# A change to a kernel

A Trainium2 kernel in raw Bass. Each change is traced through the code before it is run; then its result is given, and at the end why.

## The inputs

From the reference program:

~~~python
kernel_name = 'mk_decoder_postln_d2_seqx_r8_2ffb65'
~~~

The reference program's inputs, by name, type and shape:

~~~text
x: float32 [2, 256, 512]
ctx_4096: float32 [2, 512, 512]
mask_1x1xSxS2_ff0: float32 [1, 1, 256, 512]
L0_attn_wq: float32 [4096, 512]
L0_attn_wk: float32 [1024, 512]
L0_attn_wv: float32 [1024, 512]
L0_attn_wo: float32 [512, 4096]
L0_xattn_x1_scale: float32 [1]
L0_xattn_x1_zp: float32 [1]
L0_xattn_x2_scale: float32 [1]
L0_xattn_x2_zp: float32 [1]
L0_ffn_W_res: float32 [16, 512]
L0_ffn_W_pre: float32 [4, 512]
L0_ffn_W_post: float32 [4, 512]
L0_ffn_H_res_base: float32 [4, 4]
L0_ffn_H_pre_base: float32 [4]
L0_ffn_H_post_base: float32 [4]
L0_ffn_gate: float32 [1]
L0_ffn_W_branch: float32 [128, 128]
L1_attn_Wq: float32 [4096, 512]
L1_attn_Wk: float32 [1024, 512]
L1_attn_Wv: float32 [1024, 512]
L1_attn_Wo: float32 [512, 4096]
L1_attn_Wg: float32 [4096, 512]
L1_attn_Win: float32 [32, 512]
L1_attn_dt_bias: float32 [32]
L1_attn_A_log_bias: float32 [32]
L1_attn_gnorm_w: float32 [128]
L1_xattn_Wq: float32 [4096, 512]
L1_xattn_Wk: float32 [1024, 512]
L1_xattn_Wv: float32 [1024, 512]
L1_xattn_Wo: float32 [512, 4096]
L1_xattn_q_norm_w: float32 [128]
L1_xattn_k_norm_w: float32 [128]
L1_ffn_weight: float32 [512, 512]
L1_ffn_bias: float32 [512]
L1_ffn_lora_A: float32 [3, 16, 512]
L1_ffn_lora_B: float32 [3, 512, 16]
L1_ffn_lora_start_indices: int32 [4]
~~~

## The kernel

This version passes the check below. Parts that the changes do not touch are left out, as marked.

~~~python
from contextlib import ExitStack
import math
import concourse.bass as bass
from concourse import mybir
F32 = mybir.dt.float32
F32R = mybir.dt.float32r
BF16 = mybir.dt.bfloat16
I32 = mybir.dt.int32
ALU = mybir.AluOpType
ACT = mybir.ActivationFunctionType
AX = mybir.AxisListType
P = 128
B, L, D = 2, 256, 512
T = B * L
NT = T // P
KC = D // P
C = 512
CT = C // P
HD = 128
NG, GH = 8, 4
STEPS = GH * B
# ... lines 22 to 25 left out
SINK_BLOCK = 10
TAU = 0.1
STREAMS = 4
LORA, RANK = 3, 16
ROUND = 12582912.0
def decoder_kernel(nc, a, out):
    sems = {}
    with ExitStack() as ctx:
# ... lines 34 to 37 left out
        def over(name, shape, host, skip=0):
            return nc.alloc_sbuf_tensor_at(name, shape, F32R, offset=address[host] + skip)
        def sem(name):
            if name not in sems:
                sems[name] = ctx.enter_context(nc.semaphore(name))
            return sems[name]
        def due(value):
            return not isinstance(value, int) or value > 0
        x = sb("x", [P, NT, D])
        xT = sb("xT", [P, KC, T])
        wq = [sb(f"wq{i}", [P, KC, GH * HD]) for i in range(2)]
        wkv = [sb(f"wkv{i}", [P, KC, 2 * HD]) for i in range(2)]
        wo = [sb(f"wo{i}", [P, GH, D]) for i in range(2)]
        wg = [sb(f"wg{i}", [P, KC, GH * HD]) for i in range(2)]
# ... lines 52 to 54 left out
        attT = [sb(f"attT{i}", [P, GH, T]) for i in range(2)]
# ... lines 56 to 59 left out
        ident = sb("ident", [P, P])
# ... lines 61 to 70 left out
        half = sb("half", [P, NT])
        bank = [ctx.enter_context(nc.psum_tensor(f"bank{i}", [P, 512], F32)) for i in range(8)]
        q2 = sb("q2", [P, B * CT, D])
# ... lines 74 to 76 left out
        gate = sb("gate", [P, 4])
# ... lines 78 to 88 left out
        cols = sb("cols", [P, 10, NG * GH])
        gc = [sb(f"gc{i}", [P, 10, GH]) for i in range(2)]
        win = sb("win", [P, KC, NG * GH])
        hvec = sb("hvec", [NG * GH, 6])
        lower = sb("lower", [P, P])
        ones = sb("ones", [P, P])
        dvec = sb("dvec", [P, 4])
        yss = [sb(f"yss{i}", [P, 3, GH]) for i in range(2)]
        amask = sb("amask", [P, 2, C])
# ... lines 98 to 101 left out
        low = sb("low", [64, T])
# ... lines 103 to 105 left out
        sig = [sb(f"sig{i}", [P, GH * HD]) for i in range(2)]
        ysq = sb("ysq", [P, 2, GH * HD], BF16)
        def groups(engine, body, count=NG):
            for g in range(2):
                body(g, g)
            with engine.Fori(1, count // 2) as i:
                for p in range(2):
                    body(2 * i + p, p)
        def piped_groups(engine, body):
            for g in range(2):
                body(g, g, False)
            with engine.Fori(1, NG // 2 - 1) as i:
                for p in range(2):
                    body(2 * i + p, p, False)
            for g in range(NG - 2, NG):
                body(g, g % 2, g == NG - 1)
# ... lines 122 to 146 left out
        def product(eng, dst, lhs, rhs, start, stop):
            (a_high, a_low), (b_high, b_low) = lhs, rhs
            eng.matmul(dst, a_high, b_high, start=start, stop=False)
            eng.matmul(dst, a_low, b_high, start=False, stop=False)
            return eng.matmul(dst, a_high, b_low, start=False, stop=stop)
        def split(pool, high, low, t, ready):
            one = ones[:, 0:1].broadcast_to([P, t.shape[2]])
            for c in range(t.shape[1]):
                last = pool.tensor_tensor(high[:, c, :], t[:, c, :], one, ALU.mult)
            last.then_inc(sem("split"), 1)
            pool.wait_ge(sem("split"), ready - 1)
            for c in range(t.shape[1]):
                last = pool.tensor_tensor(low[:, c, :], t[:, c, :], high[:, c, :].bitcast(F32), ALU.subtract)
            last.then_inc(sem("split"), 1)
        def project_split(eng, dst, w, cols, rhs, done):
            for c in range(KC):
                last = product(eng, dst, (w[0][:, c, cols], w[1][:, c, cols]), (rhs[0][c][:, :], rhs[1][c][:, :]),
                               c == 0, c == KC - 1)
            last.then_inc(sem(done), 1)
        def out_split(eng, l, dst, t, heads, w):
            cols = slice(t * P, (t + 1) * P)
            for h in heads:
                last = product(eng, dst[:, :], (att_high[:, h, cols], att_low[:, h, cols]),
                               (w[0][:, h, :], w[1][:, h, :]), h == 0, h == GH - 1)
            if heads[-1] == GH - 1:
                last.then_inc(sem(f"{l}_out"), 1)
        def project(eng, dst, w, cols, rhs, done=None):
            for c in range(KC):
                last = eng.matmul(dst, w[:, c, cols], rhs[:, c, :], start=(c == 0), stop=(c == KC - 1))
            if done:
                last.then_inc(sem(done), 1)
        def out_mm(eng, l, p, dst, t, heads, cnt=None):
            for h in heads:
                last = eng.matmul(dst[:, :], attT[p][:, h, t * P:(t + 1) * P], wo[p][:, h, :],
                                  start=(h == 0), stop=(h == GH - 1))
            if heads[-1] == GH - 1:
                last.then_inc(sem(f"{l}_out"), 1)
# ... lines 184 to 189 left out
        def load_group(sp, l, g, p, extra=(), before=()):
            for name, per in before:
                sp.wait_ge(sem(name), per * (NG - 1 + g))
            for name, dst, src, used, per in (("wkv", wkv, a[f"{l}_wkv"], "kvdone", 1),
                                              ("wq", wq, a[f"{l}_wq"], "proj", 5), *extra,
                                              ("wo", wo, a[f"{l}_wo"], "out", 4)):
                if due(per * (g - 1)):
                    sp.wait_ge(sem(f"{l}_{used}"), per * (g - 1))
                sp.dma_start(dst[p][:, :, :], src[bass.ds(g, 1)].rearrange("a p c n -> (a p) c n"))\
                  .then_inc(sem(f"{l}_{name}{p}"), 16)
        att_high = over("att_high", [P, GH, T], "attT0")
        att_low = over("att_low", [P, GH, T], "attT1")
        wq_high = [over(f"wq_high{i}", [P, KC, GH * HD], f"wg{i}") for i in range(2)]
        wq_low = [over(f"wq_low{i}", [P, KC, GH * HD], f"wq{i}") for i in range(2)]
        wo_low = [over(f"wo_low{i}", [P, GH, D], f"wo{i}") for i in range(2)]
        l0_wo_high = over("l0_wo_high", [P, GH, D], "wg1")
        l0_wk = [over(f"l0_wk{i}", [P, KC, HD], f"kT{i}", T * 4) for i in range(2)]
        l0_xT = ([over(f"l0_xT_high{c}", [P, T], host, at) for c, (host, at) in
# ... lines 208 to 214 left out
        L0_SPLIT = 46
        def l0_tensor(pe):
# ... lines 217 to 219 left out
                pe.wait_ge(sem("split"), l0_wk_ready(n))
# ... lines 221 to 223 left out
            def value(n, p):
# ... lines 225 to 227 left out
                for t in range(NT):
                    for c in range(KC):
                        last = pe.matmul(bank[2][:, t * P:(t + 1) * P], xT[:, c, t * P:(t + 1) * P],
                                         wkv[p][:, c, HD:2 * HD], start=(c == 0), stop=(c == KC - 1))
# ... lines 232 to 238 stand in the diff
                    pe.wait_ge(sem("l0_unproj"), 5 * n + h)
                project_split(pe, bank[(h + 1) % 2][:, :], (wq_high[0], wq_low[p]),
                              slice(h * HD, (h + 1) * HD), l0_xT, "l0_proj")
            def body(g, p, last):
# ... lines 243 to 257 left out
                def turn_probs(s):
# ... lines 259 to 262 left out
                    src = prob[s % 2][:, 0, :]
                    for at in (0, P, 2 * P):
                        done = pe.transpose(dst[:, at:at + P], src[:, at:at + P], ident[:, :])
# ... lines 266 to 272 left out
                        pe.wait_ge(sem("att_low"), 8 * g + s - 1)
# ... lines 274 to 308 left out
                pe.wait_ge(sem("split"), l0_wo_ready(g, last))
                pe.wait_ge(sem("l0_scaled"), 8 * g + 8)
                pe.wait_ge(sem("att_low"), 8 * g + 6)
# ... lines 312 to 314 left out
                pe.wait_ge(sem("att_low"), 8 * g + 8)
                out_split(pe, "l0", bank[3], 0, [3], w)
                out_split(pe, "l0", bank[4], 1, [3], w)
# ... lines 318 to 324 stand in the diff
                query(0, 0, h)
            pe.wait_ge(sem("ld_const"), 6 * 16)
            piped_groups(nc.tensor, body)
        def l0_scalar(act):
            def value(n, p):
                act.wait_ge(sem("l0_kvdone"), n + 1)
# ... lines 331 to 334 left out
            def body(g, p, last):
                def exps(s):
# ... lines 337 to 339 left out
                    for n, (at, to) in enumerate(((0, P), (P, 3 * P))):
                        done = act.activation(prob[s % 2][:, 0, at:to], logit[s % 2][:, 0, at:to], ACT.Exp,
# ... lines 342 to 367 left out
                    act.wait_ge(sem("l0_out"), 4 * g)
# ... lines 369 to 383 left out
                pair(turned, 3)
# ... lines 385 to 394 stand in the diff
                rope_psum_copies(act, "l0", 0, h + 1, bank[(h + 1) % 2])
            piped_groups(nc.scalar, body)
        def l0_gpsimd(pool):
            def split_keys(n, p, ready):
                if due(8 * (n - p) + 16):
                    pool.wait_ge(sem(f"l0_wkv{p}"), 8 * (n - p) + 16)
                if due(5 * (n - 1) + 1):
                    pool.wait_ge(sem("l0_proj"), 5 * (n - 1) + 1)
                split(pool, l0_wk[0], l0_wk[1], wkv[p][:, :, 0:HD], ready)
            def body(g, p, last):
# ... lines 405 to 409 left out
                        pool.wait_ge(sem("l0_proj"), 5 * n)
# ... lines 411 to 414 left out
                    pool.wait_ge(sem("l0_out"), 4 * g)
# ... lines 416 to 431 left out
        def l0_vector(dve):
            def body(g, p, last):
# ... lines 434 to 452 left out
                def rest(s):
                    h, b = s // B, s % B
                    dve.wait_ge(sem("l0_headed"), 8 * g + s + 1)
                    at = (slice(None), h, slice(b * L, (b + 1) * L))
                    dve.tensor_tensor(att_low[at], bank[7 if s % 2 == 0 else 2][:, 0:L],
                                      att_high[at].bitcast(F32), ALU.subtract).then_inc(sem("att_low"), 1)
# ... lines 459 to 494 left out
                quantise(3)
# ... lines 496 to 508 stand in the diff
                rope_sum(dve, "l0", 0, h + 1, qT[0][:, h, :])
# ... lines 510 to 512 left out
            dve.tensor_scalar(gate[:, 1:2], gate[:, 0:1], -1.0, 80.0, ALU.mult, ALU.min).then_inc(sem("quant"), 1)
            piped_groups(nc.vector, body)
        TURN_BANKS = [5, 6, 7, 2]
        def ln_vector(dve, n, after=None):
# ... lines 517 to 531 left out
            pool.wait_ge(sem("half"), 1)
# ... lines 533 to 539 left out
                last.then_inc(sem("ln_turn"), 1)
        def ln_split(dve, n):
            for t in range(NT):
                dve.wait_ge(sem("ln_xT"), NT * n + t + 1)
# ... lines 544 to 550 stand in the diff
                dst = xT[:, :, t * P:(t + 1) * P] if high is None else high[:, :, t * P:(t + 1) * P]
                act.activation(dst,
                               bank[TURN_BANKS[t]][:, :].rearrange("p (c t) -> p c t", c=KC), ACT.Copy)\
                   .then_inc(sem("ln_xT"), 1)
        def fake_quant(eng, t, k, done, seen=0):
            s, z, r = quant[:, 2 * k:2 * k + 1], quant[:, 2 * k + 1:2 * k + 2], quant[:, 4 + k:5 + k]
            src, dst = t if isinstance(t, tuple) else (t, t)
# ... lines 558 to 564 left out
        def cross_vector(dve):
            q1 = attT[0]
            for t in range(NT):
                dve.wait_ge(sem("ln_xT"), t + 1)
                cols = slice(t * P, (t + 1) * P)
# ... lines 570 to 586 left out
                pe.wait_ge(sem("ln_xT"), NT * 1 + t + 1)
# ... lines 588 to 606 left out
        def step(dve, ins):
            tally[0] += 1
            ins.then_inc(sem("vector_step"), 1)
            dve.wait_ge(sem("vector_step"), tally[0])
# ... lines 611 to 712 left out
        def sink_rounds(eng, who, r0, n, h4=None, over_rows=None, over_cols=None):
# ... lines 714 to 766 left out
        def row(k):
            return qT[k // 4][0:NG * GH, k % 4, :]
# ... lines 769 to 771 left out
        def decay(b, blk):
# ... lines 773 to 792 stand in the diff
            act.activation(row(4), row(2), ACT.Ln).then_inc(sem("dt_scalar"), 1)
            act.wait_ge(sem("dt_vector"), 3)
            for b in range(B):
                last = act.activation(row(7)[:, b * L:b * L + P], row(6)[:, b * L:b * L + P], ACT.Exp, scale=-1.0,
# ... lines 797 to 809 stand in the diff
            dve.wait_ge(sem("dt_vector"), 2)
            step(dve, dve.scalar_tensor_tensor(row(3), row(2), -1.0, row(1), ALU.add, ALU.subtract))
            step(dve, dve.scalar_tensor_tensor(row(3), row(0), 0.0, row(3), ALU.max, ALU.subtract))
            dve.wait_ge(sem("dt_scalar"), 3)
# ... lines 814 to 820 left out
            dve.wait_ge(sem("dt_scalar"), 4)
            for b in range(B):
# ... lines 823 to 828 stand in the diff
                    sp.wait_ge(sem("l1_dexp"), 2 * (g - 1))
                src = a["g_rows"][bass.ds(GH * g, GH), b * L:(b + 1) * L]
                sp.dma_start(grow(b, p), src.unsqueeze(0).broadcast_to([P, GH, L])).then_inc(sem(f"l1_rows{b}{p}"), 16)
        def l1_tensor(pe):
            def body(g, p):
                turn = 8 * (g - p) + 16
# ... lines 835 to 841 stand in the diff
                    else:
# ... lines 843 to 850 stand in the diff
                        if due(6 * g + 3 * (b - 1) + n + 1):
# ... lines 852 to 855 left out
                def outputs(b):
                    pe.wait_ge(sem("l1_v"), g + 1)
                    for c in range(2):
                        n = 2 * b + c
                        pe.wait_ge(sem("l1_w"), 6 * g + 3 * b + (1 if c == 0 else 3))
                        if due(4 * g + n - 1):
                            pe.wait_ge(sem("l1_z"), 4 * g + n - 1)
                        for h in range(GH):
                            hs = slice(h * P, (h + 1) * P)
                            last = pe.matmul(bank[6 + c][:, hs], decay(b, c)[:, hs], v[p][:, 2 * b, :],
                                             start=True, stop=(c == 0))
                            if c:
                                last = pe.matmul(bank[6 + c][:, hs], decay(b, 2)[:, hs], v[p][:, 2 * b + 1, :],
                                                 start=False, stop=True)
# ... lines 870 to 900 stand in the diff
# ... lines 901 to 907 left out
# ... lines 908 to 927 stand in the diff
                        act.wait_ge(sem("l1_y"), 4 * (g - 1) + 2 * b + 2)
# ... lines 929 to 931 left out
                    act.activation(decay(b, 2), decay(b, 2), ACT.Exp).then_inc(sem("l1_dexp"), 1)
                def sigmoid(t):
                    s = sig[t % 2]
                    act.wait_ge(sem("l1_gclamp"), 4 * g + t + 1)
# ... lines 936 to 942 stand in the diff
                    act.activation(s[:, :], s[:, :], ACT.Exp, scale=-1.0).then_inc(sem("l1_sig"), 1)
                def squares(n):
                    act.wait_ge(sem("l1_y"), 4 * g + n + 1)
                    if due(4 * g + n - 1):
                        act.wait_ge(sem("l1_yrms"), 4 * g + n - 1)
                    for h in range(GH):
                        last = act.activation(ysq[:, n % 2, h * P:(h + 1) * P], bank[6 + n % 2][:, h * P:(h + 1) * P],
                                              ACT.Square, accum_out=yss[n % 2][:, 0, h:h + 1])
# ... lines 951 to 957 stand in the diff
                act.wait_ge(sem("l1_kvdone"), g + 1)
                if due(4 * (g - 1)):
                    act.wait_ge(sem("l1_y"), 4 * (g - 1))
                act.activation(v[p][:, 0:NT, :].rearrange("p a b -> p (a b)"), bank[2][:, :], ACT.Copy)\
                   .then_inc(sem("l1_v"), 1)
# ... lines 963 to 999 stand in the diff
                    dve.wait_ge(sem(f"l1_rows{b}{p}"), 8 * (g - p) + 16)
                    if due(4 * (g - 1) + 2 * b + 2):
                        dve.wait_ge(sem("l1_y"), 4 * (g - 1) + 2 * b + 2)
                    for c in range(2):
                        for h in range(GH):
                            last = dve.scalar_tensor_tensor(decay(b, 2 * c)[:, h * P:(h + 1) * P],
                                                            grow(b, p)[:, h, c * P:(c + 1) * P],
                                                            gc[p][:, 2 * b + c, h:h + 1], lower[:, :],
                                                            ALU.subtract, ALU.add)
# ... lines 1009 to 1017 stand in the diff
                    for n, col in enumerate((4 + 2 * b, 8 + b, 5 + 2 * b)):
# ... lines 1019 to 1025 left out
                def mean(n):
                    dve.wait_ge(sem("l1_ysq"), 4 * g + n + 1)
                    dve.tensor_scalar(yss[n % 2][:, 1, :], yss[n % 2][:, 0, :], 1.0 / HD, 1e-5,
                                      ALU.mult, ALU.add).then_inc(sem("l1_ymean"), 1)
# ... lines 1030 to 1041 stand in the diff
                dve.wait_ge(sem("l1_gc"), g + 1)
# ... lines 1043 to 1050 left out
                clamp(1)
# ... lines 1052 to 1066 stand in the diff
            dve.wait_ge(sem("rows_out"), 16)
            groups(nc.vector, body)
        KV_BANKS = [2, 7]
# ... lines 1070 to 1079 left out
                    sp.wait_ge(sem("kv_proj"), 4 * g + 4)
# ... lines 1081 to 1090 left out
        def kv_tensor(pe):
            def body(g, p):
                pe.wait_ge(sem(f"kv_w{p}"), 8 * (g - p) + 16)
                weights = kT[p][:, :].rearrange("p (c n) -> p c n", c=KC)
                for n in range(4):
                    if due(4 * g + n - 1):
                        pe.wait_ge(sem("kv_copied"), 4 * g + n - 1)
                    for i in range(2):
                        t = 2 * n + i
                        for c in range(KC):
                            last = pe.matmul(bank[KV_BANKS[n % 2]][:, i * 256:(i + 1) * 256],
                                             wg[t // CT][:, c, t % CT * P:(t % CT + 1) * P], weights[:, c, :],
                                             start=(c == 0), stop=(c == KC - 1))
                    last.then_inc(sem("kv_proj"), 1)
# ... lines 1105 to 1107 left out
        def kv_copy(act, unit):
            g, n = unit // 4, unit % 4
            p = g % 2
            act.wait_ge(sem("kv_proj"), unit + 1)
            if n == 0 and g >= 2:
                act.wait_ge(sem(f"kv_out{p}"), 32 * (g // 2))
            src = bank[KV_BANKS[n % 2]][:, :].rearrange("p (t c) -> p t c", t=2)
            for dst, at in ((logit, 0), (prob, HD)):
# ... lines 1116 to 1126 stand in the diff
        def x_load(sp, g, p, first=False):
            def source(name):
                return a[name][bass.ds(g, 1)]
            if first:
                sp.wait_ge(sem("l1_rope"), 5 * NG)
                sp.wait_ge(sem("l1_out"), 4 * (NG - 1 + g))
            if due(2 * (g - 1)):
                sp.wait_ge(sem("x_kturn"), 2 * (g - 1))
            for half_ in range(2):
                sp.dma_start(raw_keys(p, half_)[:, :],
                             source("kv_keys")[:, :, half_ * 512:(half_ + 1) * 512].rearrange("a p n -> (a p) n"))\
                  .then_inc(sem(f"x_keys{p}"), 16)
            if due(4 * (g - 1)):
                sp.wait_ge(sem("x_proj"), 4 * (g - 1))
            sp.dma_start(wq[p][:, :, :], source("x_wq").rearrange("a p c n -> (a p) c n"))\
              .then_inc(sem(f"x_wq{p}"), 16)
            if due(8 * (g - 1)):
                sp.wait_ge(sem("x_value"), 8 * (g - 1))
            sp.dma_start(flat(v[p]), source("kv_values").rearrange("a p n -> (a p) n")).then_inc(sem(f"x_values{p}"), 16)
            if due(4 * (g - 1)):
                sp.wait_ge(sem("x_out"), 4 * (g - 1))
            sp.dma_start(wo[p][:, :, :], source("x_wo").rearrange("a p c n -> (a p) c n"))\
              .then_inc(sem(f"x_wo{p}"), 16)
        def x_wo_ready(g, last_group=False):
            return X_SPLIT + 4 * g + (4 if last_group else 6)
        def x_wq_ready(n):
            return X_SPLIT + (2 if isinstance(n, int) and n == 0 else 4 * n)
        def x_tensor(pe):
            def query(n, p, h):
                if h == 0:
                    pe.wait_ge(sem("split"), x_wq_ready(n))
# ... lines 1158 to 1181 left out
            def body(g, p, last_group):
                n, turn = g + 1, 8 * (g - p) + 16
# ... lines 1184 to 1213 left out
                        pe.wait_ge(sem("att_low"), X_LOW + 8 * g + s - 1)
# ... lines 1215 to 1243 left out
                pe.wait_ge(sem("split"), x_wo_ready(g, last_group))
                pe.wait_ge(sem("x_scaled"), 16 * g + 16)
                pe.wait_ge(sem("att_low"), X_LOW + 8 * g + 6)
# ... lines 1247 to 1249 left out
                pe.wait_ge(sem("att_low"), X_LOW + 8 * g + 8)
# ... lines 1251 to 1341 left out
            pool.wait_ge(sem("l1_gate"), 4 * (NG - 1))
# ... lines 1343 to 1375 left out
            pool.wait_ge(sem("l1_gate"), 4 * NG)
# ... lines 1377 to 1426 left out
                                      ALU.subtract).then_inc(sem("att_low"), 1)
# ... lines 1428 to 1462 left out
                pe.wait_ge(sem("ln_xT"), NT * 5)
# ... lines 1464 to 1469 left out
                pe.wait_ge(sem("low"), 2)
# ... lines 1471 to 1485 left out
                                  sel[:, b:b + 1], None, ALU.mult).then_inc(sem("low"), 1)
# ... lines 1487 to 1492 left out
        def _(sp):
            sp.dma_start(ones[:, :], a["ones"]).then_inc(sem("ld_xT"), 16)
            sp.dma_start(xT[:, :, :], a["xT"]).then_inc(sem("ld_xT"), 16)
# ... lines 1496 to 1512 left out
            sp.wait_ge(sem("l0_score"), 8 * NG)
            sp.wait_ge(sem("l0_out"), 4 * NG)
            for b in range(B):
# ... lines 1516 to 1539 stand in the diff
            with nc.sync.Fori(1, NG // 2) as i:
                for p in range(2):
                    x_load(sp, 2 * i + p, p)
            sp.wait_ge(sem("x_proj"), 4 * (NG - 1))
            sp.dma_start(wq[0][:, :, :], a["ffn_w"]).then_inc(sem("ld_ffn"), 16)
            for dst, name in ((loraA[:, :, :], "loraA"), (loraB[:, :], "loraB"), (lim[:, :], "lim")):
                sp.dma_start(dst, a[name]).then_inc(sem("ld_ffn"), 16)
# ... lines 1547 to 1552 left out
        def _(act):
            act.preload_act_table_set("natural_log_exp_and_others")
            l0_scalar(act)
# ... lines 1556 to 1561 stand in the diff
            ln_scalar(act, 3, xT_high)
# ... lines 1563 to 1565 left out
        def _(pool):
            pool.memset(half[:, :], -0.5).then_inc(sem("half"), 1)
            l0_gpsimd(pool)
            ln_gpsimd(pool, 0)
# ... lines 1570 to 1575 stand in the diff
            ln_gpsimd(pool, 3)
            pool.memset(low[:, :], 1.0).then_inc(sem("low_ones"), 1)
# ... lines 1578 to 1581 left out
        def _(pe):
# ... lines 1583 to 1588 left out
            pe.wait_ge(sem("kv_copied"), 4 * NG)
            ln_tensor(pe, 2)
# ... lines 1591 to 1597 stand in the diff
        @block.vector
# ... lines 1599 to 1615 left out
def kernel(**inputs):
# ... lines 1617 to 1635 left out
    first = np.where(rows[:P, None] >= 107, key[None, :P], f32(1.0))
# ... lines 1637 to 1684 left out
    aps["g_rows"] = nc.dram_tensor("g_rows", (NG * GH, T), mb.dt.float32, kind="Internal").ap()
# ... lines 1686 to 1691 left out
~~~

## The check

Each version is built for the chip and then run in the instruction-level simulator with its race detector on. The run must end, and the outputs must be finite and agree with the reference within bounds. A version can fail by a data race, a semaphore race, a deadlock, NaN or inf, wrong values, a read of memory that it has not written, or a refusal by the build. The simulator fills memory that was never written with NaN and refuses most reads of bytes that still belong to an earlier tile. The race detector takes semaphore waits and drains, with what follows from them, as order. Queue order serves between TensorE's matmuls and transposes, except in the row-tile case below; on another engine it does not order a compute instruction's write after an earlier compute instruction's read, whatever the distance. It also counts as data races, when nothing orders them, two engines on one PSUM bank and 32-partition quadrant, reads included; two matmuls from different row tiles of one tiling mode into one bank and quadrant; and two Pool instructions in which different Q7 cores both read or both write the same 16 partitions, the cores being counted from each operand's start partition. A wait on an engine's compute instruction covers its earlier compute instructions. Most reads of SBUF or PSUM bytes last written under another tensor's name are refused, padding included.

## Change 1, to the kernel above

~~~diff
--- before.py
+++ after.py
@@ -232,7 +232,7 @@
                 last.then_inc(sem("l0_kvdone"), 1)
             def query(n, p, h):
                 if isinstance(n, int) and n == 0:
-                    pe.wait_ge(sem("xT_low"), 2 * KC)
+                    pe.wait_ge(sem("low_part"), 2 * KC)
                 else:
                     pe.wait_ge(sem("split"), 6 * n)
                 if due(5 * n + h):
@@ -318,7 +318,7 @@
                 pe.wait_ge(sem("l0_unproj"), 5 * (g + 2) if not last else 5 * NG)
                 out_split(pe, "l0", bank[1], 2, [0, 1, 2, 3], w)
                 out_split(pe, "l0", bank[0], 3, [0, 1, 2, 3], w)
-            pe.wait_ge(sem("xT_low"), KC)
+            pe.wait_ge(sem("low_part"), KC)
             key(0, 0)
             value(0, 0)
             for h in range(GH):
@@ -385,10 +385,10 @@
                 pair(headed, 3)
             act.wait_ge(sem("ld_xT"), 2 * 16)
             for c in range(KC):
-                act.activation(l0_xT[0][c][:, :], xT[:, c, :], ACT.Copy).then_inc(sem("first_high"), 1)
+                act.activation(l0_xT[0][c][:, :], xT[:, c, :], ACT.Copy).then_inc(sem("high_part"), 1)
             act.wait_ge(sem("l0_wq0"), 16)
             for c in range(KC):
-                act.activation(wq_high[0][:, c, :], wq[0][:, c, :], ACT.Copy).then_inc(sem("first_high"), 1)
+                act.activation(wq_high[0][:, c, :], wq[0][:, c, :], ACT.Copy).then_inc(sem("high_part"), 1)
             rope_psum_copies(act, "l0", 0, 0, bank[0])
             value(0, 0)
             for h in range(GH):
@@ -496,13 +496,13 @@
                 for t in range(NT):
                     residual_add(dve, "l0", g, t, bank[OUT_BANKS[t]])
             for c in range(KC):
-                dve.wait_ge(sem("first_high"), c + 1)
+                dve.wait_ge(sem("high_part"), c + 1)
                 dve.tensor_tensor(l0_xT[1][c][:, :], xT[:, c, :], l0_xT[0][c][:, :].bitcast(F32), ALU.subtract)\
-                   .then_inc(sem("xT_low"), 1)
+                   .then_inc(sem("low_part"), 1)
             for c in range(KC):
-                dve.wait_ge(sem("first_high"), KC + c + 1)
+                dve.wait_ge(sem("high_part"), KC + c + 1)
                 dve.tensor_tensor(wq_low[0][:, c, :], wq[0][:, c, :], wq_high[0][:, c, :].bitcast(F32),
-                                  ALU.subtract).then_inc(sem("xT_low"), 1)
+                                  ALU.subtract).then_inc(sem("low_part"), 1)
             dve.wait_ge(sem("ld_const"), 6 * 16)
             rope_sum(dve, "l0", 0, 0, kT[0][:, 0:T])
             for h in range(GH):
@@ -544,7 +544,7 @@
                 cols = slice(t * P, (t + 1) * P)
                 dve.tensor_tensor(xT_low[:, :, cols],
                                   bank[TURN_BANKS[t]][:, :].rearrange("p (c t) -> p c t", c=KC),
-                                  xT_high[:, :, cols].bitcast(F32), ALU.subtract).then_inc(sem("xT_low"), 1)
+                                  xT_high[:, :, cols].bitcast(F32), ALU.subtract).then_inc(sem("low_part"), 1)
         def ln_scalar(act, n, high=None):
             for t in range(NT):
                 act.wait_ge(sem("ln_turn"), NT * n + t + 1)
@@ -773,20 +773,52 @@
             flat = probT[b][:, :, :].rearrange("p a b -> p (a b)")
             return flat[:, blk * 512:(blk + 1) * 512] if blk < 2 else tmp[6 + b][:, :]
         L1_OUT = [1, 0, 3, 4]
+        xT_high = over("xT_high", [P, KC, T], "q2")
+        l1_xT = ([xT_high[:, c, :] for c in range(KC)],
+                 [over(f"l1_xT_low{c}", [P, T], host, T * 4)[:, :] for c, host in enumerate(("kT0", "kT1", "v0", "v1"))])
+        l1_wk = [over(f"l1_wk{i}", [P, KC, HD], "amask", i * C * 4) for i in range(2)]
+        l1_wq_high = over("l1_wq_high", [P, KC, GH * HD], "wq1")
+        l1_wg = [over(f"l1_wg_{part}", [P, KC, GH * HD], host) for part, host in (("high", "wg1"), ("low", "wg0"))]
+        l1_wo_high = over("l1_wo_high", [P, GH, D], "wo1")
+        L1_HIGH, L1_LOW, L1_ATT = 2 * KC, 2 * KC, STEPS * NG
+        def high_weights(act, high, t):
+            for c in range(KC):
+                last = act.activation(high[:, c, :], t[:, c, :], ACT.Copy)
+            last.then_inc(sem("high_part"), 1)
+        def low_weights(eng, done, high, low, t):
+            for c in range(KC):
+                last = eng.tensor_tensor(low[:, c, :], t[:, c, :], high[:, c, :].bitcast(F32), ALU.subtract)
+            last.then_inc(sem(done), 1)
+        def l1_wo_high_at(g):
+            return L1_HIGH + 2 + KC + 3 * g + 1
+        def l1_high_first(act):
+            act.wait_ge(sem("l1_wq0"), 16)
+            high_weights(act, l1_wq_high, wq[0])
+            act.wait_ge(sem("l1_wg0"), 16)
+            high_weights(act, l1_wg[0], wg[0])
+        def l1_split_keys(pool, n, p):
+            if due(8 * (n - p) + 16):
+                pool.wait_ge(sem(f"l1_wkv{p}"), 8 * (n - p) + 16)
+            if due(5 * (n - 1) + 1):
+                pool.wait_ge(sem("l1_proj"), 5 * (n - 1) + 1)
+            split(pool, l1_wk[0], l1_wk[1], wkv[p][:, :, 0:HD], L0_SPLIT + 4 * n + 2)
         def dt_tensor(pe):
             pe.wait_ge(sem("ld_l1"), 16 * 4)
             pe.wait_ge(sem("ln_xT"), NT * 3)
             for c in range(KC):
-                last = pe.matmul(bank[0][0:NG * GH, :], win[:, c, :], xT[:, c, :], start=(c == 0), stop=(c == KC - 1))
+                last = pe.matmul(bank[7][0:NG * GH, :], win[:, c, :], xT[:, c, :], start=(c == 0), stop=(c == KC - 1))
             last.then_inc(sem("dt"), 1)
+        def dt_turn(pe):
             pe.wait_ge(sem("dt_vector"), 4)
             for n in range(10):
                 src, at = ((row(6), n * P), (row(5), (n - 4) * P), (row(7), (n - 8) * L))[(n >= 4) + (n >= 8)]
-                last = pe.transpose(bank[1][:, n * 32:(n + 1) * 32], src[:, at:at + P], ident[0:32, 0:32])
+                last = pe.transpose(bank[5][:, n * 32:(n + 1) * 32], src[:, at:at + P], ident[0:32, 0:32])
             last.then_inc(sem("dt_turn"), 1)
         def dt_scalar(act):
             act.wait_ge(sem("ld_l1"), 16 * 4)
             act.activation(hvec[:, 2:3], hvec[:, 1:2], ACT.Exp).then_inc(sem("dt_scalar"), 1)
+            for c in range(KC):
+                act.activation(xT_high[:, c, :], xT[:, c, :], ACT.Copy).then_inc(sem("high_part"), 1)
             act.wait_ge(sem("dt_vector"), 1)
             act.activation(row(1), row(1), ACT.Exp).then_inc(sem("dt_scalar"), 1)
             act.wait_ge(sem("dt_vector"), 2)
@@ -797,13 +829,17 @@
                                       bias=row(6)[:, b * L + P - 1:b * L + P])
             last.then_inc(sem("dt_scalar"), 1)
             act.wait_ge(sem("dt_turn"), 1)
-            act.activation(cols[:, :, :].rearrange("p a b -> p (a b)"), bank[1][:, 0:320], ACT.Copy)\
+            act.activation(cols[:, :, :].rearrange("p a b -> p (a b)"), bank[5][:, 0:320], ACT.Copy)\
                .then_inc(sem("dt_scalar"), 1)
         def dt_vector(dve):
             dve.wait_ge(sem("dt_scalar"), 1)
             step(dve, dve.tensor_scalar(hvec[:, 3:4], hvec[:, 2:3], -1.0, None, ALU.mult))
+            for c in range(KC):
+                dve.wait_ge(sem("high_part"), L1_HIGH + 2 + c + 1)
+                dve.tensor_tensor(l1_xT[1][c], xT[:, c, :], l1_xT[0][c].bitcast(F32), ALU.subtract)\
+                   .then_inc(sem("low_part"), 1)
             dve.wait_ge(sem("dt"), 1)
-            step(dve, dve.tensor_scalar(row(0), bank[0][0:NG * GH, :], hvec[:, 0:1], None, ALU.add))
+            step(dve, dve.tensor_scalar(row(0), bank[7][0:NG * GH, :], hvec[:, 0:1], None, ALU.add))
             dve.scalar_tensor_tensor(row(1), row(0), -1.0, row(0), ALU.mult, ALU.min).then_inc(sem("dt_vector"), 1)
             dve.wait_ge(sem("dt_scalar"), 2)
             dve.tensor_scalar(row(2), row(1), 1.0, None, ALU.add).then_inc(sem("dt_vector"), 1)
@@ -823,6 +859,30 @@
                 last = dve.tensor_tensor(row(7)[:, b * L:b * L + P], row(7)[:, b * L:b * L + P],
                                          row(5)[:, b * L:b * L + P], ALU.mult)
             last.then_inc(sem("dt_vector"), 1)
+        def weights_of(name, g):
+            return a[name][bass.ds(g, 1)].rearrange("a p c n -> (a p) c n")
+        def l1_load_keys(sp, g, p):
+            if due(g - 1):
+                sp.wait_ge(sem("l1_kvdone"), g - 1)
+            sp.dma_start(wkv[p][:, :, :], weights_of("l1_wkv", g)).then_inc(sem(f"l1_wkv{p}"), 16)
+        def l1_load_queries(sp, g):
+            if due(5 * g):
+                sp.wait_ge(sem("l1_proj"), 5 * g)
+            sp.dma_start(wq[0][:, :, :], weights_of("l1_wq", g)).then_inc(sem("l1_wq0"), 16)
+        def l1_load_gates(sp, g):
+            if due(4 * g):
+                sp.wait_ge(sem("l1_gate"), 4 * g)
+            sp.dma_start(wg[0][:, :, :], weights_of("l1_wg", g)).then_inc(sem("l1_wg0"), 16)
+        def l1_load_outputs(sp, g):
+            if due(4 * g):
+                sp.wait_ge(sem("l1_out"), 4 * g)
+            sp.dma_start(wo[0][:, :, :], weights_of("l1_wo", g)).then_inc(sem("l1_wo0"), 16)
+        def l1_load_ahead(sp, g, p):
+            l1_load_keys(sp, g, p)
+            l1_load_rows(sp, g, p)
+            l1_load_queries(sp, g)
+            l1_load_gates(sp, g)
+            l1_load_outputs(sp, g)
         def l1_load_rows(sp, g, p):
             for b in range(B):
                 if due(2 * (g - 1)):
@@ -835,7 +895,8 @@
                 def q(h, waits):
                     if due(waits):
                         pe.wait_ge(sem("l1_unproj"), waits)
-                    project(pe, bank[(h + 1) % 2][:, :], wq[p], slice(h * HD, (h + 1) * HD), xT, "l1_proj")
+                    project_split(pe, bank[(h + 1) % 2][:, :], (l1_wq_high, wq_low[0]),
+                                  slice(h * HD, (h + 1) * HD), l1_xT, "l1_proj")
                 def gates(t):
                     if t < 2:
                         pe.wait_ge(sem("l1_unproj"), 5 * g + 4 + t)
@@ -843,8 +904,9 @@
                         if due(4 * g + t - 1):
                             pe.wait_ge(sem("l1_gclamp"), 4 * g + t - 1)
                     for c in range(KC):
-                        last = pe.matmul(bank[(t + 1) % 2][:, :], xT[:, c, t * P:(t + 1) * P], wg[p][:, c, :],
-                                         start=(c == 0), stop=(c == KC - 1))
+                        last = product(pe, bank[(t + 1) % 2][:, :],
+                                       [part[c][:, t * P:(t + 1) * P] for part in l1_xT],
+                                       [part[:, c, :] for part in l1_wg], c == 0, c == KC - 1)
                     last.then_inc(sem("l1_gate"), 1)
                 def scores(b):
                     for n, (kt, qt) in enumerate(((0, 0), (0, 1), (1, 1))):
@@ -870,31 +932,33 @@
                         last.then_inc(sem("l1_y"), 1)
                 def turn_z(n):
                     pe.wait_ge(sem("l1_z"), 4 * g + n + 1)
-                    pe.wait_ge(sem("l1_headed"), 4 * g + n)
+                    pe.wait_ge(sem("att_low"), L1_ATT + 4 * g + n)
                     for h in range(GH):
                         last = pe.transpose(bank[2][:, h * P:(h + 1) * P],
-                                            q2[:, 4 * p + n, h * P:(h + 1) * P], ident[:, :])
+                                            q2[:, KC + n, h * P:(h + 1) * P], ident[:, :])
                     last.then_inc(sem("l1_zturn"), 1)
                 def out_tile(t):
-                    pe.wait_ge(sem("l1_headed"), 4 * g + t + 1)
-                    out_mm(pe, "l1", p, bank[L1_OUT[t]], t, [0, 1, 2, 3])
-                pe.wait_ge(sem(f"l1_wkv{p}"), turn)
+                    pe.wait_ge(sem("att_low"), L1_ATT + 4 * g + t + 1)
+                    out_split(pe, "l1", bank[L1_OUT[t]], t, [0, 1, 2, 3], (l1_wo_high, wo_low[0]))
+                pe.wait_ge(sem("split"), L0_SPLIT + 4 * g + 2)
                 if due(4 * (g - 1) + 2):
                     pe.wait_ge(sem("l1_added"), 4 * (g - 1) + 2)
-                project(pe, bank[0][:, :], wkv[p], slice(0, HD), xT, "l1_proj")
-                if due(4 * g):
-                    pe.wait_ge(sem("l1_headed"), 4 * g)
+                project_split(pe, bank[0][:, :], l1_wk, slice(0, HD), l1_xT, "l1_proj")
+                pe.wait_ge(sem(f"l1_wkv{p}"), turn)
+                pe.wait_ge(sem("att_low"), L1_ATT + 4 * g)
                 for t in range(NT):
                     for c in range(KC):
                         last = pe.matmul(bank[2][:, t * P:(t + 1) * P], xT[:, c, t * P:(t + 1) * P],
                                          wkv[p][:, c, HD:2 * HD], start=(c == 0), stop=(c == KC - 1))
                 last.then_inc(sem("l1_kvdone"), 1)
-                pe.wait_ge(sem(f"l1_wq{p}"), turn)
+                pe.wait_ge(sem("split"), L0_SPLIT + 4 * g + 3)
                 q(0, 0)
+                if isinstance(g, int) and g == 0:
+                    dt_turn(pe)
                 q(1, 5 * g + 1)
                 q(2, 5 * g + 2)
                 q(3, 5 * g + 3)
-                pe.wait_ge(sem(f"l1_wg{p}"), turn)
+                pe.wait_ge(sem("split"), L0_SPLIT + 4 * g + 4)
                 gates(0)
                 gates(1)
                 pe.wait_ge(sem("l1_rope"), 5 * g + 5)
@@ -908,20 +972,20 @@
                 pe.wait_ge(sem("l1_v"), g + 1)
                 turn_z(0)
                 turn_z(1)
-                pe.wait_ge(sem(f"l1_wo{p}"), turn)
+                outputs(1)
+                pe.wait_ge(sem("low_part"), L1_LOW + KC + g + 1)
                 pe.wait_ge(sem("l1_gclamp"), 4 * g + 4)
                 out_tile(0)
-                outputs(1)
                 out_tile(1)
                 turn_z(2)
                 turn_z(3)
                 pe.wait_ge(sem("l1_w"), 6 * g + 6)
                 out_tile(2)
                 out_tile(3)
-            pe.wait_ge(sem("dt_scalar"), 5)
+            pe.wait_ge(sem("low_part"), L1_LOW + KC)
             groups(nc.tensor, body)
         def l1_scalar(act):
-            def body(g, p):
+            def body(g, p, last_group):
                 def decays(b):
                     act.wait_ge(sem(f"l1_rows{b}{p}"), 8 * (g - p) + 16)
                     if due(4 * (g - 1) + 2 * b + 2):
@@ -936,7 +1000,7 @@
                     if due(4 * g + t - 1):
                         act.wait_ge(sem("l1_sil"), 4 * g + t - 1)
                     at = 3 * (4 * g + t)
-                    act.activation(s[:, :], q2[:, 4 * p + t, :], ACT.Exp, scale=-1.0).then_inc(sem("l1_sig"), 1)
+                    act.activation(s[:, :], q2[:, KC + t, :], ACT.Exp, scale=-1.0).then_inc(sem("l1_sig"), 1)
                     act.wait_ge(sem("l1_sig"), at + 1)
                     act.activation(s[:, :], s[:, :], ACT.Ln, bias=ones[:, 0:1]).then_inc(sem("l1_sig"), 1)
                     act.wait_ge(sem("l1_sig"), at + 2)
@@ -951,7 +1015,9 @@
                     last.then_inc(sem("l1_ysq"), 1)
                 def headed(n):
                     act.wait_ge(sem("l1_zturn"), 4 * g + n + 1)
-                    act.activation(attT[p][:, :, n * P:(n + 1) * P],
+                    if due(4 * g):
+                        act.wait_ge(sem("l1_out"), 4 * g)
+                    act.activation(att_high[:, :, n * P:(n + 1) * P],
                                    bank[2][:, :].rearrange("p (h t) -> p h t", h=GH), ACT.Copy,
                                    scale=dvec[:, 0:1]).then_inc(sem("l1_headed"), 1)
                 rope_psum_copies(act, "l1", g, 0, bank[0])
@@ -963,37 +1029,62 @@
                 for j in range(4):
                     rope_psum_copies(act, "l1", g, j + 1, bank[(j + 1) % 2])
                 decays(0)
+                act.wait_ge(sem("l1_wo0"), 16 * (g + 1))
+                high_weights(act, l1_wo_high, wo[0])
                 sigmoid(0)
                 sigmoid(1)
                 decays(1)
+                if not last_group:
+                    act.wait_ge(sem("l1_wq0"), 16 * (g + 2))
+                    high_weights(act, l1_wq_high, wq[0])
                 sigmoid(2)
                 sigmoid(3)
                 squares(0)
                 squares(1)
-                if due(4 * (g - 1)):
-                    act.wait_ge(sem("l1_out"), 4 * (g - 1))
                 headed(0)
                 headed(1)
+                if not last_group:
+                    act.wait_ge(sem("l1_wg0"), 16 * (g + 2))
+                    high_weights(act, l1_wg[0], wg[0])
                 squares(2)
                 squares(3)
                 headed(2)
                 headed(3)
-            groups(nc.scalar, body)
+            piped_groups(nc.scalar, body)
+        def l1_gpsimd_first(pool):
+            l1_split_keys(pool, 0, 0)
+            pool.wait_ge(sem("high_part"), L1_HIGH + 1)
+            low_weights(pool, "split", l1_wq_high, wq_low[0], wq[0])
         def l1_gpsimd(pool):
-            def body(g, p):
+            def body(g, p, last_group):
+                n = g + 1
+                def gated(t):
+                    pool.wait_ge(sem("l1_sig"), 3 * (4 * g + t + 1))
+                    pool.tensor_tensor(q2[:, KC + t, :], q2[:, KC + t, :], sig[t % 2][:, :],
+                                       ALU.mult).then_inc(sem("l1_sil"), 1)
                 for j in range(5):
                     rope_sin_part(pool, "l1", g, j)
+                if not last_group:
+                    l1_split_keys(pool, n, 1 - p)
+                gated(0)
+                gated(1)
+                if not last_group:
+                    pool.wait_ge(sem("high_part"), l1_wo_high_at(g) + 1)
+                    low_weights(pool, "split", l1_wq_high, wq_low[0], wq[0])
+                gated(2)
+                gated(3)
                 for t in range(NT):
-                    pool.wait_ge(sem("l1_sig"), 3 * (4 * g + t + 1))
-                    pool.tensor_tensor(q2[:, 4 * p + t, :], q2[:, 4 * p + t, :], sig[t % 2][:, :],
-                                       ALU.mult).then_inc(sem("l1_sil"), 1)
-                for n in range(NT):
-                    pool.wait_ge(sem("l1_ymean"), 4 * g + n + 1)
-                    if due(4 * g + n - 1):
-                        pool.wait_ge(sem("l1_z"), 4 * g + n - 1)
-                    pool.tensor_tensor(yss[n % 2][:, 2, :], yss[n % 2][:, 1, :], half[:, :], ALU.pow)\
+                    pool.wait_ge(sem("l1_ymean"), 4 * g + t + 1)
+                    if due(4 * g + t - 1):
+                        pool.wait_ge(sem("l1_z"), 4 * g + t - 1)
+                    pool.tensor_tensor(yss[t % 2][:, 2, :], yss[t % 2][:, 1, :], half[:, :], ALU.pow)\
                         .then_inc(sem("l1_yrms"), 1)
-            groups(nc.gpsimd, body)
+                if not last_group:
+                    pool.wait_ge(sem("high_part"), l1_wo_high_at(g) + 2)
+                    low_weights(pool, "split", l1_wg[0], l1_wg[1], wg[0])
+            pool.wait_ge(sem("high_part"), L1_HIGH + 2)
+            low_weights(pool, "split", l1_wg[0], l1_wg[1], wg[0])
+            piped_groups(nc.gpsimd, body)
         def l1_vector(dve):
             def body(g, p):
                 def exponents(b):
@@ -1009,9 +1100,9 @@
                     last.then_inc(sem("l1_dsub"), 1)
                 def clamp(t):
                     dve.wait_ge(sem("l1_gate"), 4 * g + t + 1)
-                    if due(4 * (g - 1) + t - 3):
-                        dve.wait_ge(sem("l1_zturn"), 4 * (g - 1) + t - 3)
-                    dve.tensor_scalar(q2[:, 4 * p + t, :], bank[(t + 1) % 2][:, :], -44.0, None, ALU.max)\
+                    if due(4 * (g - 1) + t + 1):
+                        dve.wait_ge(sem("l1_zturn"), 4 * (g - 1) + t + 1)
+                    dve.tensor_scalar(q2[:, KC + t, :], bank[(t + 1) % 2][:, :], -44.0, None, ALU.max)\
                        .then_inc(sem("l1_gclamp"), 1)
                 def weights(b):
                     dve.wait_ge(sem("l1_dexp"), 2 * g + b + 1)
@@ -1030,12 +1121,18 @@
                 def gated(n):
                     dve.wait_ge(sem("l1_yrms"), 4 * g + n + 1)
                     dve.wait_ge(sem("l1_sil"), 4 * g + n + 1)
-                    z = q2[:, 4 * p + n, :]
+                    z = q2[:, KC + n, :]
                     for h in range(GH):
                         hs = slice(h * P, (h + 1) * P)
                         last = dve.scalar_tensor_tensor(z[:, hs], bank[6 + n % 2][:, hs],
                                                         yss[n % 2][:, 2, h:h + 1], z[:, hs], ALU.mult, ALU.mult)
                     last.then_inc(sem("l1_z"), 1)
+                def rest(n):
+                    dve.wait_ge(sem("l1_headed"), 4 * g + n + 1)
+                    at = (slice(None), slice(None), slice(n * P, (n + 1) * P))
+                    dve.scalar_tensor_tensor(att_low[at], bank[2][:, :].rearrange("p (h t) -> p h t", h=GH),
+                                             dvec[:, 0:1], att_high[at].bitcast(F32), ALU.mult, ALU.subtract)\
+                       .then_inc(sem("att_low"), 1)
                 if due(6 * (g - 1)):
                     dve.wait_ge(sem("l1_w"), 6 * (g - 1))
                 dve.tensor_copy(gc[p][:, :, :], cols[:, :, bass.ds(GH * g, GH)]).then_inc(sem("l1_gc"), 1)
@@ -1052,15 +1149,21 @@
                 weights(0)
                 clamp(2)
                 clamp(3)
+                dve.wait_ge(sem("high_part"), l1_wo_high_at(g))
+                low_weights(dve, "low_part", l1_wo_high, wo_low[0], wo[0])
                 mean(0)
                 mean(1)
                 gated(0)
                 gated(1)
                 weights(1)
+                rest(0)
+                rest(1)
                 mean(2)
                 mean(3)
                 gated(2)
                 gated(3)
+                rest(2)
+                rest(3)
                 for t in range(NT):
                     residual_add(dve, "l1", g, t, bank[L1_OUT[t]])
             dve.wait_ge(sem("dt_scalar"), 5)
@@ -1116,11 +1219,10 @@
                 last = act.activation(flat(dst[p])[:, n * 256:(n + 1) * 256].rearrange("p (t c) -> p t c", t=2),
                                       src[:, :, at:at + HD], ACT.Copy)
             last.then_inc(sem("kv_copied"), 1)
-        xT_high = over("xT_high", [P, KC, T], "q2")
         xT_low = over("xT_low", [P, KC, T], "xT")
         x_xT = [[t[:, c, :] for c in range(KC)] for t in (xT_high, xT_low)]
-        X_SPLIT = L0_SPLIT
-        X_LOW = 8 * NG
+        X_SPLIT = L0_SPLIT + 4 * NG
+        X_LOW = (STEPS + NT) * NG
         wo_high = over("wo_high", [P, GH, D], "q2", KC * T * 4)
         def raw_keys(p, half_):
             return tmp[4 * p + half_]
@@ -1516,24 +1618,24 @@
                 sp.dma_start(wg[b][:, :, :], a["ctxT"][b]).then_inc(sem(f"ld_ctxT{b}"), 16)
             for g in range(2):
                 kv_weights_load(sp, g, g)
-            for g in range(2):
-                load_group(sp, "l1", g, g, (), (("l0_kvdone", 1), ("l0_proj", 5), ("l0_out", 4)))
+            for name, per in (("l0_kvdone", 1), ("l0_proj", 5)):
+                sp.wait_ge(sem(name), per * NG)
+            l1_load_keys(sp, 0, 0)
+            l1_load_queries(sp, 0)
+            l1_load_outputs(sp, 0)
             kv_sync(sp)
-            gate_load = (("wg", wg, a["l1_wg"], "gate", 4),)
-            for g in range(2):
-                sp.wait_ge(sem("kv_proj"), 4 * NG)
-                sp.dma_start(wg[g][:, :, :], a["l1_wg"][g]).then_inc(sem(f"l1_wg{g}"), 16)
-            for g in range(2):
-                sp.wait_ge(sem(f"kv_out{g}"), 32 * NG // 2)
+            sp.wait_ge(sem("kv_proj"), 4 * NG)
+            l1_load_gates(sp, 0)
+            for p in range(2):
+                sp.wait_ge(sem(f"kv_out{p}"), 32 * NG // 2)
             sp.wait_ge(sem("dt_vector"), 3)
             sp.dma_start(a["g_rows"], row(6)).then_inc(sem("rows_out"), 16)
             sp.wait_ge(sem("rows_out"), 16)
-            for g in range(2):
-                l1_load_rows(sp, g, g)
+            l1_load_rows(sp, 0, 0)
+            l1_load_ahead(sp, 1, 1)
             with nc.sync.Fori(1, NG // 2) as i:
                 for p in range(2):
-                    load_group(sp, "l1", 2 * i + p, p, gate_load)
-                    l1_load_rows(sp, 2 * i + p, p)
+                    l1_load_ahead(sp, 2 * i + p, p)
             for g in range(2):
                 x_load(sp, g, g, True)
             sp.dma_start(amask[:, :, :], a["amask"]).then_inc(sem("ld_mask"), 16)
@@ -1556,6 +1658,7 @@
             ln_scalar(act, 0)
             mix_scalar(act)
             sink_scalar(act)
+            l1_high_first(act)
             ln_scalar(act, 2)
             dt_scalar(act)
             l1_scalar(act)
@@ -1570,6 +1673,7 @@
             ln_gpsimd(pool, 1)
             mix_gpsimd(pool)
             sink_gpsimd(pool)
+            l1_gpsimd_first(pool)
             ln_gpsimd(pool, 2)
             l1_gpsimd(pool)
             x_gpsimd_first(pool)
@@ -1591,7 +1695,7 @@
             dt_tensor(pe)
             l1_tensor(pe)
             ln_tensor(pe, 3)
-            pe.wait_ge(sem("xT_low"), 2 * KC + NT)
+            pe.wait_ge(sem("low_part"), L1_LOW + KC + NG + NT)
             x_tensor(pe)
             ln_tensor(pe, 4)
             ffn_tensor(pe)
~~~

### Trace

**Step 1. The hunks in order.**
- Query and key waits, ACT and DVE first copies, `ln_split`: `xT_low` becomes `low_part`, `first_high` becomes `high_part`.
- Before `dt_tensor`: `xT_high` over `q2`; `l1_xT_low` over the upper halves of kT0, kT1, v0, v1; `l1_wk` over `amask`; high weights over wq1, wg1, wo1.
- `dt_tensor`: bank 0 becomes 7. `dt_turn` is split off and uses bank 5. `dt_scalar` writes `xT_high`; `dt_vector` writes the low part.
- New loaders put every group's l1 wq, wg and wo in slot 0; wkv and rows still alternate.
- `l1_tensor`: split products, `dt_turn` inside group 0, `outputs(1)` before `out_tile(0)`, new waits.
- `l1_scalar` and `l1_gpsimd`: high and low copies, `piped_groups`, gates in `q2[:, KC + t]`.
- `l1_vector`: `low_weights` for wo, `rest(n)`, new clamp wait.
- `X_SPLIT`, `X_LOW` and the final `low_part` count move.
- The sync program and the per-engine call lists change. `x_load` does not.

**Step 2. Do the counts agree?**
- `high_part`: 8 in layer 0, `l1_high_first` gives 9 and 10, `dt_scalar` 11 to 14. Group g then gives 15+3g (wo), 16+3g (wq), 17+3g (wg). `l1_wo_high_at(g)` = 8+2+4+3g+1 = 15+3g.
- `low_part`: 8, then 12, then 13+g. PE waits for 8+4+g+1. The final wait is 8+4+8+4 = 24, which includes four from `ln_split`.
- `split`: keys 0 give 47 and 48, wq 49, wg 50. Body 0 gives 51, 52, 53, 54. PE in group 1 waits for 52, 53, 54. The end is 78 = `X_SPLIT`.
- `att_low`: 64, plus 4 per group, gives 96 = 12*8 = `X_LOW`.

All counts match.

**Step 3. Can the new waits close a cycle?** In group g PE runs `turn_z(0)`, `turn_z(1)`, `outputs(1)`. `turn_z(1)` needs `rest(0)`, which DVE reaches after `weights(1)`. That needs scores for b=1. The call is in lines 901-907, left out, and no printed line after `turn_z` holds it, so it must precede. `outputs(1)` needs z at 4g+1 and 4g+2, given by `gated(0)` and `gated(1)`. ACT waits for `l1_wq0` at 16(g+2) after `decays(1)`; that load needs `l1_proj` 5(g+1), which PE reaches at `q(3)`. The wg load needs `l1_gate` 4(g+1), and ACT asks for it only after `headed(1)`. No cycle appears in the printed lines.

**Step 4. Are the banks of the dt phase safe?** Bank 7 was a turn bank; `dt_tensor` waits for `ln_xT` at NT*3. DVE reads it before the dt chain ends, long before `l1_w`, which `outputs(0)` needs. Bank 5 is written by `dt_turn` and read by ACT before `dt_scalar` 5. DVE waits for 5 before its body, and PE waits for `l1_rope` 5 before scores. Closed.

**Step 5. Does `dt_scalar` read a settled `xT`?** `ln_scalar(act, 2)` writes `xT` on ACT and increments `ln_xT`. `dt_scalar` then waits only for `ld_l1`, runs one small Exp on `hvec`, and reads `xT[:, c, :]`, whose last 128 columns come from the t=3 write. No printed wait for `ln_xT` 12 stands between. The Trainium skill's VectorE page says that same-engine read after write needs a semaphore, and reports a stale ScalarE accumulator too, though one intervening op removed it on silicon. The neighbouring code waits for its own work (`sigmoid` on `l1_sig`). This is a suspected race, depending on how the detector treats one intervening instruction.

**Step 6. Are the slot 0 weights safe inside layer 1?** For wq, `l1_load_queries(sp, g)` waits for `l1_proj` 5g. At g=1 that is 5, all of group 0's projections, so neither `wq_low[0]` nor `l1_wq_high` is still read. wg waits for `l1_gate` 4g, wo for `l1_out` 4g. The in-place low writes come after `high_part` for the same buffer. At g=7, wo[0] is reloaded once `l1_out` reaches 28. Group transitions within the layer hold.

**Step 7. What follows the last group?** `x_load(sp, 0, 0, True)` waits for `l1_rope` 5*NG = 40 and for `l1_out` at `4 * (NG - 1 + g)` = 28. With g=0 none of its `due` waits applies: `2 * (g - 1)`, `4 * (g - 1)` and `8 * (g - 1)` are negative. `l1_out` 28 is the end of group 6. Group 7 used slot 1 before, so slot 0 was free then. Now group 7 uses slot 0 too.

**Step 8. wq[0] in that load.** `l1_rope` 40 implies all 40 rotated projections, so the reads of `wq_low[0]` in group 7 are finished. This access is ordered.

**Step 9. wo[0] in that load.** The sync queue issues group 7's `l1_load_outputs`, then `sp.dma_start(wo[p][:, :, :], source("x_wo")...)` with p=0. No wait on `l1_wo0` at 128 or on `l1_out` at 32 stands between. ACT's `high_weights(act, l1_wo_high, wo[0])`, DVE's `low_weights(dve, "low_part", l1_wo_high, wo_low[0], wo[0])` and PE's `out_split(... wo_low[0])` of group 7 touch the same bytes. The rope wait covers rotation only. ACT's copy comes after its rope copies, DVE's subtraction after `clamp(3)`, PE's reads later still. Even the two DMAs are unordered: the skill's DMA page says that one queue does not order two DMAs, only the completion semaphore does. This is a data race on every schedule.

**Step 10. v[0] in that load.** `sp.dma_start(flat(v[p]), source("kv_values")...)` covers all of v0. Its upper half is `l1_xT_low2`, at offset T*4 = 2048 bytes. PE's `gates(t)` reads every part of `l1_xT`. In group 7, gates(2) and gates(3) are not in the printed calls before `pe.wait_ge(sem("l1_rope"), 5 * g + 5)`, so they follow the wait that also releases the DMA. Nothing orders the DMA after those reads. This is a second race, and a late read could also meet bytes under the name v0.

**Step 11. Remaining places.** `l1_wk` over `amask`: two parts of 2048 bytes fit 4096, and the mask load comes after `x_load(sp, 1, 1, True)`, which waits for `l1_out` 32. `xT_high` fills q2 rows 0 to 3 and the gates rows 4 to 7, so they are disjoint. The clamp wait 4(g-1)+t+1 covers the single-buffered gate rows. `headed` waits for `l1_out` 4g before overwriting `att_high`, and `rest` comes after `headed`.

**Step 12. Weighing.** Counts, cycles and banks hold. The certain fault is at the handover: `x_load` for group 0 is released by `l1_out` 28 while the last l1 group still uses wo[0] and the low part in v0. The missing `ln_xT` wait in `dt_scalar` would be met earlier and is the same kind. Wrong values or a read under a foreign name could follow from the overwrite, but the unordered accesses are the first-ranked fault. The forecast is a data race.

Verdict before the run: it fails with a data race (chance of passing: 4 in 100).

### Result

The version failed with a data race.

~~~text
RaceCondition: Single-core race (core 0)
READ(xT) without proper synchronization with prior op WRITE(xT) which is Activation instruction #492, but this READ is only synchronized with Activation instructions through #487.
Prior Instruction I-1284 : ACT Activation wait:S[ln_turn]>=9 out=[dt.float32@xT_set:[[2048, 128], [512, 4], [1, 128]]] in=[dt.float32@bank5_set:[[512, 128], [1, 512]], 0, 1, 0] func=ActivationFunctionType.Copy  update:S[ln_xT]++1
Current Instruction I-1293 : ACT Activation out=[dt.float32r@xT_high_68_set:[[2048, 128], [1, 512]]] in=[dt.float32@xT_set:[[2048, 128], [1, 512]], 0, 1, 0] func=ActivationFunctionType.Copy  update:S[high_part]++1
~~~

## Trying a fix

Step 5 found this: READ(xT), I-1293, is the `xT_high` copy in `dt_scalar`; WRITE(xT), I-1284, is Activation #492, and ACT is synchronized only through #487. A wait on `ln_xT` supplies the order. The handover race of steps 9 and 10 is mended at `l1_out`.

~~~diff
--- before.py
+++ after.py
@@ -818,4 +818,5 @@
             act.wait_ge(sem("ld_l1"), 16 * 4)
             act.activation(hvec[:, 2:3], hvec[:, 1:2], ACT.Exp).then_inc(sem("dt_scalar"), 1)
+            act.wait_ge(sem("ln_xT"), NT * 3)
             for c in range(KC):
                 act.activation(xT_high[:, c, :], xT[:, c, :], ACT.Copy).then_inc(sem("high_part"), 1)
@@ -1232,5 +1233,5 @@
             if first:
                 sp.wait_ge(sem("l1_rope"), 5 * NG)
-                sp.wait_ge(sem("l1_out"), 4 * (NG - 1 + g))
+                sp.wait_ge(sem("l1_out"), 4 * NG)
             if due(2 * (g - 1)):
                 sp.wait_ge(sem("x_kturn"), 2 * (g - 1))
~~~

`ln_xT` reaches 12 through four increments per norm, all issued by ACT before the copies, so the wait ends and orders every `xT` write. `l1_out` at 32 follows all group 7 reads of `wo[0]` and `v0`, and no layer 1 work needs the later loads, so no cycle arises. The risk is a further race against left-out lines, such as those that reuse `q2` or the banks. A pass is somewhat more likely than not. Chance of passing: 66 in 100.

The patched version passed the check.

The run confirms that the `ln_xT` wait closes the reported race, and no later fault showed; the patched version was not run on a chip. The patch cures the fault. The ACT call for norm 1 is among the left-out lines, but `dt_tensor` already waits for the same count of `ln_xT`. The `l1_out` hunk was not tested alone, so the pass does not show that it was needed. Waiting for 32 before all of group 0's loads orders more than steps 9 and 10 ask for, since the key and `wq[0]` loads wait as well. A narrower place is just before the `flat(v[p])` load, which the `wo[p]` load follows; it was not tried, and other uses of the key buffers in `tmp` are left out.

## Why change 1 failed

In the kernel before the change `dt_scalar` read no `xT`. In the dt phase the reader was the matmul in `dt_tensor`, behind `pe.wait_ge(sem("ln_xT"), NT * 3)`.

The deciding rule comes from the message and the check: issue order on ACT does not order a read after a write. The Trainium skill's VectorE page gives that rule too, but the intervening instruction that removed staleness there was a DVE op. Harm on a chip is therefore unclear here.

The trace in hindsight. The forecast of a data race was right. Step 5 found the cause but left open the effect of "one intervening instruction"; the message settles that the Exp does not help. The message names the t = 0 write, while step 5 dwelt on t = 3; both lie in the row read. Step 12 ranked the handover as the certain fault, although it expected the missing wait to be met earlier.

Steps 3 and 10 lean partly on left-out calls.

The handover races of steps 9 and 10 were not reached by the failing run. The code supports step 9: 4 * (8 - 1 + 0) = 28. The patched version waits for 32 there, so its pass does not show whether the check would have reported them.

To carry over. When a change adds a reader of a buffer on the same queue that wrote it, on an engine other than TensorE, check for a wait or a drain from which it follows that the last write of the bytes read has completed. When double-buffered weights move to one slot, recheck the next phase's first-load waits, which may still allow one group in flight.
